# A change to a kernel

A Trainium2 kernel in raw Bass. Each change is traced through the code before it is run; then its result is given, and at the end why.

## The inputs

From the reference program:

~~~python
kernel_name = 'mk_rec_standalone_d1_rec_r8_06926e'
_drawn_inputs = setup_inputs
def setup_inputs(seed: int=0):
    np.random.seed(seed)
    _w = jnp.asarray
    def _rec_inputs():
        import jax
        import jax.numpy as jnp
        _rk = jax.random.key(seed)
        r_inputs = -0.000292821 + 1.00034 * jax.random.normal(jax.random.fold_in(_rk, 1), (1024, 32, 64), jnp.float32)
        return r_inputs
    r_inputs = _rec_inputs()
    def _L0_rec_setup():
        import jax, jax.numpy as jnp
        import numpy as np
        B, F_SIZE, DIM = (256, 32, 64)
        LAYER_SIZES = (128, 128)
        def _cin_forward(inputs, Ws, bs):
            batch, _, dim = inputs.shape
            x0 = inputs
            h = inputs
            finals = []
            n_layers = len(Ws)
            for i in range(n_layers):
                H = h.shape[1]
                M = x0.shape[1]
                z = jnp.einsum('bhd,bmd->bhmd', h, x0).reshape(batch, H * M, dim)
                out = jnp.einsum('bcd,oc->bod', z, Ws[i]) + bs[i][None, :, None]
                out = jax.nn.relu(out)
                size = Ws[i].shape[0]
                if i != n_layers - 1:
                    h = out[:, :size // 2, :]
                    finals.append(out[:, size // 2:, :])
                else:
                    finals.append(out)
            result = jnp.concatenate(finals, axis=1)
            return jnp.sum(result, axis=-1)
        key = jax.random.key(seed)
        k1, k2, k3 = jax.random.split(key, 3)
        inputs = jax.random.normal(k1, (B, F_SIZE, DIM), dtype=jnp.float32)
        W0 = jax.random.normal(k2, (128, F_SIZE * F_SIZE), dtype=jnp.float32) * 0.03
        b0 = jnp.zeros((128,), dtype=jnp.float32)
        W1 = jax.random.normal(k3, (128, 64 * F_SIZE), dtype=jnp.float32) * 0.03
        b1 = jnp.zeros((128,), dtype=jnp.float32)
        return {'inputs': inputs, 'W0': W0, 'b0': b0, 'W1': W1, 'b1': b1}
    _L0_rec_all = _L0_rec_setup()
    _L0_rec_in = {k: v for k, v in _L0_rec_all.items() if k in ('W0', 'b0', 'W1', 'b1')}
    del _L0_rec_all
    return {'r_inputs': r_inputs, 'L0_rec_W0': _L0_rec_in['W0'], 'L0_rec_b0': _L0_rec_in['b0'], 'L0_rec_W1': _L0_rec_in['W1'], 'L0_rec_b1': _L0_rec_in['b1']}
def setup_inputs(seed=0):
    import zlib
    import numpy as np
    out = dict(_drawn_inputs(seed))
    spreads = {'L0_rec_b0': (0.0, 0.1), 'L0_rec_b1': (0.0, 0.1)}
    factors = {}
    for name, (base, spread) in spreads.items():
        noise = np.random.default_rng([zlib.crc32(name.encode()), seed]).standard_normal(out[name].shape)
        drawn = base * np.exp(spread * noise) if base else spread * noise
        out[name] = jnp.asarray(drawn.astype(out[name].dtype))
    for name, factor in factors.items():
        out[name] = (out[name] * factor).astype(out[name].dtype)
    return out
~~~

## The kernel

This version passes the check below.

~~~python
from contextlib import ExitStack
import concourse.bass as bass
from concourse import mybir
F32 = mybir.dt.float32
F32R = mybir.dt.float32r
ALU = mybir.AluOpType
ACT = mybir.ActivationFunctionType
AX_X = mybir.AxisListType.X
P = 128
N = 512
H = 64
DIM = 64
BPC = N // DIM
BODY = 4
LEAD = 3
RING = 4
GPC = 5
SPLIT1 = 3
SPLIT0 = (2, 1, 2, 1)
assert LEAD < BODY and (BODY * GPC) % RING == 0
PAIRS = 40
COPY1, COPY2, COPY3 = [(0, 0, 40)], [(40, 0, 24), (104, 24, 16)], [(64, 0, 40)]
def past(count, n):
    return not isinstance(count, int) or count >= n
def build(nc, fields, spread, w0, w0swap, w1, takes, b0, b1, outT):
    S = fields.shape[1]
    CHUNKS = S // N
    BATCH = S // DIM
    assert CHUNKS % BODY == 0
    with ExitStack() as ctx:
        def sb(name, shape, dt=F32):
            return ctx.enter_context(nc.sbuf_tensor(name, shape, dt))
        def ps(name, shape):
            return ctx.enter_context(nc.psum_tensor(name, shape, F32))
        def sem(name):
            return ctx.enter_context(nc.semaphore(name))
        qv = sb("qv", [P, BODY, 5, N])
        au = sb("au", [P, 2, 2, N])
        z = sb("z", [P, RING, 4, N])
        zh = sb("zh", [P, RING, SPLIT1, N], F32R)
        zl = sb("zl", [P, RING, SPLIT1, N], F32R)
        pair_h = sb("pair_h", [P, 2, N], F32R)
        pair_l = sb("pair_l", [P, N], F32R)
        h = sb("h", [H, 2, N])
        p_sb = sb("p_sb", [P, 2, 4, N])
        r1 = sb("r1", [P, N])
        staged_w1 = p_sb[:, 1].rearrange("p i n -> p (i n)").rearrange("p (s o) -> p s o", o=P)
        staged = z[:, RING - 1].rearrange("p s n -> p (s n)").rearrange("p (s o) -> p s o", o=P)
        staged_w0, staged_w0swap = staged[:, 0:5], staged[:, 5:10]
        w0f = sb("w0f", [P, 5, P])
        w0h = sb("w0h", [P, 5, P], F32R)
        w0l = sb("w0l", [P, 5, P], F32R)
        wuv_low = sb("wuv_low", [P, P])
        wuv = sb("wuv", [P, P], F32R)
        w1f = sb("w1f", [P, 4, P])
        w1h = sb("w1h", [P, 16, P], F32R)
        w1l = sb("w1l", [P, 16, P], F32R)
        takes_sb = sb("takes_sb", [P, 2])
        b0_sb = sb("b0_sb", [P, 1])
        b1_sb = sb("b1_sb", [P, 1])
        sum0 = sb("sum0", [P, BATCH + BODY * BPC])
        sum1 = sb("sum1", [P, BATCH])
        p_ps = ps("p_ps", [P, 4, N])
        au_ps = ps("au_ps", [P, 2, N])
        out0 = ps("out0", [P, N])
        out1 = ps("out1", [P, N])
        w0_loaded = sem("w0_loaded")
        w1_loaded = sem("w1_loaded")
        qv_loaded = [sem(f"qv_loaded{s}") for s in range(BODY)]
        au_loaded = [sem(f"au_loaded{s}") for s in range(BODY)]
        w0f_ready = sem("w0f_ready")
        w0h_ready = sem("w0h_ready")
        w0l_ready = sem("w0l_ready")
        w1h_ready = sem("w1h_ready")
        w1l_ready = sem("w1l_ready")
        au_ready = sem("au_ready")
        z_ready = sem("z_ready")
        zh_ready = sem("zh_ready")
        zl1_ready = sem("zl1_ready")
        zl0_pool_ready = sem("zl0_pool_ready")
        zl0_ready = sem("zl0_ready")
        pair_ready = sem("pair_ready")
        pair_h_ready = sem("pair_h_ready")
        pair_l_ready = sem("pair_l_ready")
        group_done = sem("group_done")
        layer0_done = sem("layer0_done")
        h_ready = sem("h_ready")
        p_spread = [sem(f"p_spread{s}") for s in range(2)]
        p_ready = sem("p_ready")
        r1_ready = sem("r1_ready")
        sum0_ready = sem("sum0_ready")
        sum1_ready = sem("sum1_ready")
        stored = sem("stored")
        block = ctx.enter_context(nc.Block())
        def is_last(c, n=1):
            return isinstance(c, int) and c >= CHUNKS - n
        def leads(c):
            return LEAD + (min(c, CHUNKS - LEAD) if isinstance(c, int) else c)
        def group1(c, j):
            return 4 * c + leads(c) + j
        def slot1(c, k, j):
            return (group1(c, j) if isinstance(c, int) else k * GPC + LEAD + j) % RING
        def group0(c):
            return c if isinstance(c, int) and c < LEAD else c * GPC + 4 - 4 * LEAD
        def slot0(c, k):
            return (group0(c) if isinstance(c, int) else k * GPC + 4 - 4 * LEAD) % RING
        def run(eng, chunk):
            for k in range(BODY):
                chunk(k, k)
            with eng.Fori(BODY, CHUNKS - BODY, BODY) as base:
                for k in range(BODY):
                    chunk(base + k, k)
            for k in range(BODY):
                chunk(CHUNKS - BODY + k, k)
        def next_(k, n=1):
            return (k + n) % BODY
        @block.sync
        def _(sp):
            def load_au(c, k):
                if past(c, 2):
                    sp.wait_ge(au_ready, c - 1)
                sp.dma_start(au[:, k % 2], spread[0:2, :, bass.ds(c * N, N)].rearrange("a p n -> p a n")).then_inc(au_loaded[k], 16)
            def load_qv(c, k):
                if past(c, BODY):
                    sp.wait_ge(z_ready, (c - BODY) * GPC + LEAD + 4)
                sp.dma_start(qv[:, k, 0:4], bass.AP(fields.tensor, c * N, [[0, 16], [4 * S, 8], [S, 4], [1, N]])).then_inc(qv_loaded[k], 16)
                sp.dma_start(qv[:, k, 4], spread[2, :, bass.ds(c * N, N)]).then_inc(qv_loaded[k], 16)
            def spread_h(c, k):
                sp.wait_ge(h_ready, c + 1)
                for i in range(4):
                    sp.dma_start(p_sb[:, k % 2, i], h[i:H:4, k % 2].unsqueeze(1).to_broadcast([H // 4, 8, N])).then_inc(p_spread[k % 2], 16)
            def chunk(c, k):
                if not past(c, LEAD):
                    load_qv(c, k)
                if not is_last(c):
                    load_au(c + 1, next_(k))
                if isinstance(c, int) and c == 3:
                    sp.wait_ge(w1l_ready, 1)
                if past(c, 2):
                    spread_h(c - 2, next_(k, -2))
                if past(c, LEAD):
                    load_qv(c, k)
            sp.dma_start(staged_w0, w0).then_inc(w0_loaded, 16)
            sp.dma_start(staged_w0swap, w0swap).then_inc(w0_loaded, 16)
            load_au(0, 0)
            run(sp, chunk)
            spread_h(CHUNKS - 2, BODY - 2)
            spread_h(CHUNKS - 1, BODY - 1)
            sp.wait_ge(sum0_ready, CHUNKS)
            sp.wait_ge(sum1_ready, CHUNKS)
            sp.dma_start(outT[0:64, :], sum0[H:P, 0:BATCH]).then_inc(stored, 16)
            sp.dma_start(outT[64:192, :], sum1[:, :]).then_inc(stored, 16)
            sp.wait_ge(stored, 32)
        @block.scalar
        def _(act):
            act.dma_start(takes_sb[:], takes).then_inc(w0_loaded, 16)
            act.dma_start(b0_sb[:], b0).then_inc(w0_loaded, 16)
            def fetch(c, k):
                act.wait_ge(au_loaded[k], 16 * (c // BODY + 1))
                if past(c, 1):
                    act.wait_ge(pair_l_ready, 2 * c)
                nc.scalar.activation(au_ps[:], au[:, k % 2], ACT.Copy).then_inc(au_ready, 1)
            def high(group, slot, split):
                act.wait_ge(z_ready, group + 1)
                nc.scalar.activation(zh[:, slot, 0:split], z[:, slot, 0:split], ACT.Copy).then_inc(zh_ready, 1)
            def high1(c, k, i):
                high(group1(c, i), slot1(c, k, i), SPLIT1)
            def high0(c, k):
                high(group0(c), slot0(c, k), SPLIT0[k])
            def high_pair(c):
                act.wait_ge(pair_ready, c + 1)
                if past(c, 1):
                    act.wait_ge(layer0_done, c)
                nc.scalar.activation(pair_h[:], au_ps[:], ACT.Copy).then_inc(pair_h_ready, 1)
            def relu_h(c, k):
                act.wait_ge(layer0_done, c + 1)
                nc.scalar.activation(h[:, k % 2], out0[0:H], ACT.Relu, bias=b0_sb[0:H]).then_inc(h_ready, 1)
            def fetch_p(c, k, half):
                if half == 0:
                    act.wait_ge(p_spread[k % 2], 4 * 16 * (c // 2 + 1))
                if past(c, 1):
                    act.wait_ge(z_ready, group1(c - 1, 2 * half + 1) + 1)
                some = slice(2 * half, 2 * half + 2)
                nc.scalar.activation(p_ps[:, some], p_sb[:, k % 2, some], ACT.Copy).then_inc(p_ready, 1)
            def sums0(c):
                for b in range(BPC):
                    row = out0[H:P, b * DIM:(b + 1) * DIM]
                    last = nc.scalar.activation(row, row, ACT.Relu, bias=b0_sb[H:P],
                                                accum_out=sum0[H:P, bass.ds(c * BPC + b, 1)])
                last.then_inc(sum0_ready, 1)
            def relu1(c):
                act.wait_ge(group_done, group1(c, 3) + 1)
                if past(c, 1):
                    act.wait_ge(sum1_ready, c)
                nc.scalar.activation(r1[:], out1[:], ACT.Relu, bias=b1_sb[:]).then_inc(r1_ready, 1)
            fetch(0, 0)
            act.wait_ge(w0f_ready, 1)
            nc.scalar.activation(w0h[:], w0f[:], ACT.Copy).then_inc(w0h_ready, 1)
            high0(0, 0)
            high_pair(0)
            fetch(1, 1)
            high0(1, 1)
            relu_h(0, 0)
            high_pair(1)
            sums0(0)
            fetch(2, 2)
            high0(2, 2)
            act.wait_ge(w1_loaded, 3 * 16)
            nc.scalar.activation(w1h[:], staged_w1, ACT.Copy).then_inc(w1h_ready, 1)
            relu_h(1, 1)
            sums0(1)
            high_pair(2)
            fetch_p(0, 0, 0)
            fetch_p(0, 0, 1)
            def chunk(c, k):
                high1(c, k, 0)
                if not is_last(c, LEAD):
                    fetch(c + LEAD, next_(k, LEAD))
                if past(c, 1):
                    relu1(c - 1)
                high1(c, k, 1)
                if not is_last(c):
                    fetch_p(c + 1, next_(k), 0)
                if not is_last(c, 2):
                    relu_h(c + 2, next_(k, 2))
                high1(c, k, 2)
                high1(c, k, 3)
                if not is_last(c, 2):
                    sums0(c + 2)
                if not is_last(c, LEAD):
                    high0(c + LEAD, next_(k, LEAD))
                    high_pair(c + LEAD)
                if not is_last(c):
                    fetch_p(c + 1, next_(k), 1)
            run(act, chunk)
            relu1(CHUNKS - 1)
        @block.gpsimd
        def _(pool):
            pool.wait_ge(qv_loaded[0], 2 * 16)
            for dst, src in ((staged_w1, w1), (b1_sb[:], b1), (w1f[:], w1.rearrange("p (i j) o -> p i j o", i=4)[:, :, 3])):
                pool.dma_start(dst, src).then_inc(w1_loaded, 16)
            def low0(c, k):
                if SPLIT0[k] > 1:
                    slot = slot0(c, k)
                    pool.wait_ge(zh_ready, group0(c) + 1)
                    nc.gpsimd.tensor_tensor(zl[:, slot, 1], z[:, slot, 1], zh[:, slot, 1].bitcast(F32), ALU.subtract).then_inc(zl0_pool_ready, 1)
            low0(0, 0)
            low0(1, 1)
            low0(2, 2)
            def chunk(c, k):
                for i in range(4):
                    slot = slot1(c, k, i)
                    pool.wait_ge(zh_ready, group1(c, i) + 1)
                    nc.gpsimd.tensor_tensor(zl[:, slot], z[:, slot, 0:SPLIT1], zh[:, slot].bitcast(F32), ALU.subtract).then_inc(zl1_ready, 1)
                if not is_last(c, LEAD):
                    low0(c + LEAD, next_(k, LEAD))
            run(pool, chunk)
        @block.vector
        def _(dve):
            def products0(c, k):
                slot = slot0(c, k)
                dve.wait_ge(qv_loaded[k], 2 * 16 * (c // BODY + 1))
                dve.wait_ge(au_ready, c + 1)
                if past(c, LEAD):
                    dve.wait_ge(group_done, group0(c) - RING + 1)
                nc.vector.tensor_tensor(z[:, slot, 0:3], au_ps[:, 0].unsqueeze(1).to_broadcast([P, 3, N]), qv[:, k, 0:3], ALU.mult).then_inc(z_ready, 1)
            def products_pair(c, k):
                dve.wait_ge(z_ready, group0(c) + 1)
                nc.vector.tensor_tensor(au_ps[:], au_ps[:], qv[:, k, 3:5], ALU.mult).then_inc(pair_ready, 1)
            def products1(c, k, i):
                slot = slot1(c, k, i)
                if i % 2 == 0:
                    dve.wait_ge(p_ready, 2 * c + i // 2 + 1)
                if past(group1(c, i), RING):
                    dve.wait_ge(group_done, group1(c, i) - RING + 1)
                nc.vector.tensor_tensor(z[:, slot], p_ps[:, i].unsqueeze(1).to_broadcast([P, 4, N]), qv[:, k, 0:4], ALU.mult).then_inc(z_ready, 1)
            def low0(c, k):
                slot = slot0(c, k)
                dve.wait_ge(zh_ready, group0(c) + 1)
                nc.vector.tensor_tensor(zl[:, slot, 0], z[:, slot, 0], zh[:, slot, 0].bitcast(F32), ALU.subtract).then_inc(zl0_ready, 1)
            def low_pair(c):
                dve.wait_ge(pair_h_ready, c + 1)
                nc.vector.tensor_tensor(pair_h[64:64 + PAIRS, 1], au_ps[64:64 + PAIRS, 1], pair_h[64:64 + PAIRS, 1].bitcast(F32), ALU.subtract).then_inc(pair_l_ready, 1)
                nc.vector.tensor_tensor(pair_l[:], au_ps[:, 0], pair_h[:, 0].bitcast(F32), ALU.subtract).then_inc(pair_l_ready, 1)
            def sums1(c):
                dve.wait_ge(r1_ready, c + 1)
                nc.vector.tensor_reduce(sum1[:, bass.ds(c * BPC, BPC)], r1[:].rearrange("p (b d) -> p b d", d=DIM), AX_X, ALU.add).then_inc(sum1_ready, 1)
            dve.wait_ge(w0_loaded, 4 * 16)
            nc.vector.tensor_tensor(w0f[:], staged_w0, staged_w0swap, ALU.add).then_inc(w0f_ready, 1)
            dve.wait_ge(w0h_ready, 1)
            nc.vector.tensor_tensor(w0l[:], w0f[:], w0h[:].bitcast(F32), ALU.subtract).then_inc(w0l_ready, 1)
            dve.wait_ge(w0l_ready, 1)
            nc.vector.tensor_scalar(wuv_low[:], w0l[:, 4].bitcast(F32), takes_sb[:, 1:2], None, ALU.mult).then_inc(w0l_ready, 1)
            dve.wait_ge(w0l_ready, 2)
            nc.vector.scalar_tensor_tensor(wuv[:], w0h[:, 4].bitcast(F32), takes_sb[:, 0:1], wuv_low[:], ALU.mult, ALU.add).then_inc(w0l_ready, 1)
            products0(0, 0)
            products_pair(0, 0)
            low0(0, 0)
            low_pair(0)
            products0(1, 1)
            products_pair(1, 1)
            low0(1, 1)
            low_pair(1)
            products0(2, 2)
            products_pair(2, 2)
            dve.wait_ge(w1h_ready, 1)
            nc.vector.tensor_tensor(w1l[:], staged_w1, w1h[:].bitcast(F32), ALU.subtract).then_inc(w1l_ready, 1)
            low0(2, 2)
            low_pair(2)
            def chunk(c, k):
                products1(c, k, 0)
                if past(c, 1) and not is_last(c, 2):
                    low0(c + 2, next_(k, 2))
                    low_pair(c + 2)
                products1(c, k, 1)
                products1(c, k, 2)
                products1(c, k, 3)
                if past(c, 1):
                    sums1(c - 1)
                if not is_last(c, LEAD):
                    products0(c + LEAD, next_(k, LEAD))
                    products_pair(c + LEAD, next_(k, LEAD))
            run(dve, chunk)
            sums1(CHUNKS - 1)
        @block.tensor
        def _(pe):
            def contract1(c, k, i):
                slot = slot1(c, k, i)
                if i == 0 and past(c, 1):
                    pe.wait_ge(r1_ready, c)
                pe.wait_ge(zh_ready, group1(c, i) + 1)
                for j in range(SPLIT1):
                    nc.tensor.matmul(out1[:], w1h[:, 4 * i + j], zh[:, slot, j], start=i == 0 and j == 0, stop=False)
                    nc.tensor.matmul(out1[:], w1l[:, 4 * i + j], zh[:, slot, j], start=False, stop=False)
                nc.tensor.matmul(out1[:], w1f[:, i], z[:, slot, 3], start=False, stop=False)
                pe.wait_ge(zl1_ready, 4 * c + i + 1)
                for j in range(SPLIT1):
                    last = nc.tensor.matmul(out1[:], w1h[:, 4 * i + j], zl[:, slot, j], start=False, stop=i == 3 and j == SPLIT1 - 1)
                last.then_inc(group_done, 1)
            def contract0(c, k):
                slot = slot0(c, k)
                if past(c, 1):
                    pe.wait_ge(h_ready, c)
                    pe.wait_ge(sum0_ready, c)
                pe.wait_ge(zh_ready, group0(c) + 1)
                for j in range(SPLIT0[k]):
                    nc.tensor.matmul(out0[:], w0h[:, j], zh[:, slot, j], start=j == 0, stop=False)
                    nc.tensor.matmul(out0[:], w0l[:, j], zh[:, slot, j], start=False, stop=False)
                for j in range(SPLIT0[k], 3):
                    nc.tensor.matmul(out0[:], w0f[:, j], z[:, slot, j], start=False, stop=False)
                pe.wait_ge(pair_h_ready, c + 1)
                nc.tensor.matmul(out0[:], w0h[:, 3], pair_h[:, 0], start=False, stop=False)
                nc.tensor.matmul(out0[:], w0l[:, 3], pair_h[:, 0], start=False, stop=False)
                pe.wait_ge(zl0_ready, c + 1)
                if SPLIT0[k] > 1:
                    pe.wait_ge(zl0_pool_ready, c // 2 + 1)
                for j in range(SPLIT0[k]):
                    last = nc.tensor.matmul(out0[:], w0h[:, j], zl[:, slot, j], start=False, stop=False)
                last.then_inc(group_done, 1)
                pe.wait_ge(pair_l_ready, 2 * (c + 1))
                nc.tensor.matmul(out0[:], w0h[:, 3], pair_l[:], start=False, stop=False)
                nc.tensor.matmul(out0[:], wuv[:], pair_h[:, 1], start=False, stop=True).then_inc(layer0_done, 1)
            pe.wait_ge(w0h_ready, 1)
            pe.wait_ge(w0l_ready, 3)
            for c in range(LEAD):
                contract0(c, c)
            pe.wait_ge(w1_loaded, 3 * 16)
            pe.wait_ge(w1h_ready, 1)
            pe.wait_ge(w1l_ready, 1)
            def chunk(c, k):
                for i in range(4):
                    contract1(c, k, i)
                if not is_last(c, LEAD):
                    contract0(c + LEAD, next_(k, LEAD))
            run(pe, chunk)
def kernel(r_inputs, L0_rec_W0, L0_rec_b0, L0_rec_W1, L0_rec_b1):
    import numpy as np
    import concourse.bacc as bacc
    from concourse.bass_utils import run_bass_kernel_spmd
    x = np.asarray(r_inputs)
    B, M, D = x.shape
    fields = np.ascontiguousarray(np.transpose(x, (1, 0, 2))).reshape(M, B * D)
    pairs = np.array([(4 * k + i, 4 * k + j) for k in range(4) for i in range(4) for j in range(i, 4)])
    s, i, mb = (t.reshape(-1) for t in np.meshgrid(np.arange(4), np.arange(4), np.arange(8), indexing="ij"))
    block = np.where(s < 3, (mb + s + 1) % 8, 4 + mb % 4)
    fa = (4 * block + i)[:, None]
    fq = 4 * mb[:, None] + np.arange(4)[None, :]
    w0t = np.concatenate([np.asarray(L0_rec_W0).T, np.zeros((1, 128), np.float32)], axis=0)
    uv = np.zeros((P, 2), int)
    rows = np.full((P, 5), 1024)
    swapped = np.full((P, 5), 1024)
    rows[:, 0:4] = fa * 32 + fq
    swapped[:, 0:4] = np.where(block[:, None] != mb[:, None], fq * 32 + fa, 1024)
    takes = np.zeros((P, 2), np.float32)
    for part, copy in ((0, COPY1), (1, COPY2), (0, COPY3)):
        for first, pair, n in copy:
            u, v = pairs[pair:pair + n, 0], pairs[pair:pair + n, 1]
            uv[first:first + n] = pairs[pair:pair + n]
            rows[first:first + n, 4] = u * 32 + v
            swapped[first:first + n, 4] = np.where(u != v, v * 32 + u, 1024)
            takes[first:first + n, part] = 1
    w1 = np.asarray(L0_rec_W1).reshape(128, 16, 4, 8, 4).transpose(1, 3, 2, 4, 0).reshape(128, 16, 128)
    spread = fields[np.stack([fa[:, 0], uv[:, 0], uv[:, 1]])]
    arrays = {"fields": fields, "spread": spread, "w0": w0t[rows], "w0swap": w0t[swapped], "w1": w1, "takes": takes,
              "b0": np.asarray(L0_rec_b0).reshape(128, 1), "b1": np.asarray(L0_rec_b1).reshape(128, 1)}
    arrays = {name: np.ascontiguousarray(a) for name, a in arrays.items()}
    nc = bacc.Bacc("TRN2", target_bir_lowering=False, num_devices=1)
    args = [nc.dram_tensor(name, a.shape, mybir.dt.from_np(a.dtype), kind="ExternalInput").ap() for name, a in arrays.items()]
    outT = nc.dram_tensor("outT", (192, B), F32, kind="ExternalOutput").ap()
    build(nc, *args, outT)
    res = run_bass_kernel_spmd(nc, [arrays], core_ids=[0])
    return np.ascontiguousarray(res.results[0]["outT"].T)
~~~

## The check

Each version is built for the chip and then run in the instruction-level simulator with its race detector on. The run must end, and the outputs must be finite and agree with the reference within bounds. A version can fail by a data race, a semaphore race, a deadlock, NaN or inf, wrong values, a read of memory that it has not written, or a refusal by the build. The simulator fills memory that was never written with NaN and refuses most reads of bytes that still belong to an earlier tile.

## Change 1, to the kernel above

~~~diff
--- before.py
+++ after.py
@@ -16,7 +16,7 @@
 RING = 4
 GPC = 5
 SPLIT1 = 3
-SPLIT0 = (2, 1, 2, 1)
+SPLIT0 = (2, 1, 1, 1)
 assert LEAD < BODY and (BODY * GPC) % RING == 0
 PAIRS = 40
 COPY1, COPY2, COPY3 = [(0, 0, 40)], [(40, 0, 24), (104, 24, 16)], [(64, 0, 40)]
~~~

### Trace

1. One hunk. `SPLIT0 = (2, 1, 2, 1)` becomes `(2, 1, 1, 1)`, so entry k = 2 drops from 2 to 1. The readers are `high0` (width of the `zh` copy), the Pool `low0` (guard and its increment of `zl0_pool_ready`), and `contract0` (three loops over j, and the guarded wait on `zl0_pool_ready`). No shape, bank or tile size changes: `zh` and `zl` are sized by `SPLIT1`.

2. Operands for c = 2, k = 2, slot 2. `high0` now writes `zh[:, 2, 0:1]`. PE reads `zh[:, 2, 0]`, and `range(1, 3)` sends j = 1, 2 through `w0f[:, j], z[:, slot, j]`, both float32. Is `z[:, 2, 1]` written and ordered before PE? `products0` writes `z[:, slot, 0:3]` and increments `z_ready`; `high` waits `z_ready` at group + 1; PE waits `zh_ready` at `group0(c) + 1`. The chain holds. `w0f` is ready because PE waits `w0h_ready`, whose producer waits `w0f_ready`. Values also stay sound: column 1 is a full float32 product instead of the three split terms. Closed.

3. Low part for k = 2. The loop `for j in range(SPLIT0[k])` reads only `zl[:, 2, 0]`, which the vector `low0` writes and `zl0_ready` covers with `pe.wait_ge(zl0_ready, c + 1)`. Nothing reads `zl[:, 2, 1]` in this contraction, so dropping the Pool write leaves no unwritten read. `last` is still bound, so `group_done` is still incremented for each group. Closed.

4. Count of `zl0_pool_ready`. Its only producer is the Pool line under `if SPLIT0[k] > 1:`. Before the change it fired for k = 0 and k = 2: chunks 0, 2, 4, giving 1, 2, 3. Now it fires only for k = 0: chunk 0 gives 1, chunk 4 gives 2, chunk 8 gives 3. The consumer is `pe.wait_ge(zl0_pool_ready, c // 2 + 1)`, unchanged. For c = 0 it asks 1, which is met. For c = 1, 2, 3 the guard skips it. For c = 4 it asks 4 // 2 + 1 = 3, while Pool has produced only 2 after `low0(4, 0)`. Suspicion: can the third increment, from `low0(8, 0)`, arrive while PE stands at c = 4?

5. PE's position. `contract0(4, 0)` is issued at the end of PE chunk 1, in the static prologue. CHUNKS = 65536 / 512 = 128. Completed groups by then: 0, 1, 2 from the lead; 3 to 6 for layer 1 of chunk 0; `group0(3)` = 15 + 4 - 12 = 7; `group1(1, j)` = 4 + 4 + j = 8 to 11. `group_done` is 12. Group 12 is `group0(4)` = 20 - 8, whose increment comes after the blocked wait, as does `layer0_done` reaching 5.

6. What runs ahead. In chunk 2 `group1(2, j)` is 8 + 5 + j = 13 to 16. ACT runs `high1(2, 2, 0)`, then `high1(2, 2, 1)`, then `relu_h(4, 0)`, which waits `layer0_done` at 5; it is 4. ACT stops no later than there, with `zh_ready` at most 15. The vector engine also meets `products1(2, 2, 3)`, which asks `group_done` at 16 - 4 + 1 = 13 against 12.

7. Pool in turn. It needs `zh_ready` at 16 for `group1(2, 2)` = 15, and ACT has given at most 15, so Pool stops in chunk 2. `low0(8, 0)` lies at the end of Pool chunk 5 and asks `zh_ready` at `group0(8) + 1` = 40 - 8 + 1 = 33. It cannot be reached without PE passing c = 4. The cycle is PE to Pool to ACT to PE, and it does not depend on timing.

8. Other places. The epilogue and Fori waits have the same mismatch (c = 124 asks 63, production would be 32), but they are never reached. `zl0_pool_ready` has a single incrementing engine, so no other increment can meet its waits. Before the stall, the only altered accesses are those of steps 2 and 3, both ordered; no race or NaN comes from them. The assertion on LEAD, BODY and GPC is untouched, and no operand becomes illegal.

9. Weighing. The data path of the narrowed split is sound, but the divisor 2 in the Pool wait still counts two split chunks per body of four. The first unmet wait is at chunk 4, certain on every schedule. The forecast is a hang, with PE waiting for 3 on `zl0_pool_ready` that stays at 2 or less.

Verdict before the run: it deadlocks (chance of passing: 2 in 100).

### Result

The version deadlocked.

~~~text
DeadlockException: Deadlock detected!
simulate(): machine quiescent with 33 timeline(s) still parked — deadlock:
  core 0 I-1040: parked on SemWait { wait: SyncWait { sync_type: semaphore, id: 117, ant_name: Some("zh_ready"), wait_mode: sem_ge_imm, wait_value: Some(16), wait_reg: None }, receive_overhead_ns: 35 }
  core 0 I-1282: parked on SemWait { wait: SyncWait { sync_type: semaphore, id: 124, ant_name: Some("group_done"), wait_mode: sem_ge_imm, wait_value: Some(13), wait_reg: None }, receive_overhead_ns: 7 }
  core 0 I-153: parked on SemWait { wait: SyncWait { sync_type: semaphore, id: 126, ant_name: Some("h_ready"), wait_mode: sem_ge_reg, wait_value: None, wait_reg: Some("SP_tmp_87") }, receive_overhead_ns: 0 }
[cut]
~~~

## Trying a fix

Step 4 already found the fault: `zl0_pool_ready` is asked for 3 at chunk 4 after two increments. The message's `group_done` 13 matches step 6, and `zh_ready` 16 matches step 7. The PE's own wait likely lies in the cut. The divisor must count one split chunk per body.

~~~diff
--- before.py
+++ after.py
@@ -354,5 +354,5 @@
                 pe.wait_ge(zl0_ready, c + 1)
                 if SPLIT0[k] > 1:
-                    pe.wait_ge(zl0_pool_ready, c // 2 + 1)
+                    pe.wait_ge(zl0_pool_ready, c // BODY + 1)
                 for j in range(SPLIT0[k]):
                     last = nc.tensor.matmul(out0[:], w0h[:, j], zl[:, slot, j], start=False, stop=False)
~~~

Only k = 0 splits, so c is a multiple of 4 whenever the wait is issued. It asks 1 at c = 0, 2 at c = 4 and 32 at c = 124, which are exactly Pool's increments. Inside `Fori`, `c // BODY` already serves `qv_loaded`. Slot reuse still goes through `group_done`, and column 1 for k = 2 takes the ordered full float32 path. The small remaining risk is an ordering that the dropped wait gave silently; none shows in the code. Chance of passing: 95 in 100.

The patched version passed the check.

The run confirms the new target at all the guarded chunks, on the simulator only, since the patched version was not run on a chip. The patch cures the fault and gives up neither the narrowed split nor any overlap. "Only k = 0 splits" is false: every chunk splits column 0, and k = 0 alone also splits column 1. The place of PE's wait in the message was a guess at left-out lines. `c // BODY + 1` must be mended again if a later `SPLIT0` has more than one entry above 1.

## Why change 1 failed

The rule comes from the code: a wait whose target is a formula of c holds only while the guarded increment fires as often as the formula counts. Before the change, entries 0 and 2 of `SPLIT0` were both above 1, so Pool incremented at every even chunk, and that protected `c // 2 + 1`.

A chip would be harmed too: the wait can never be met, and the Trainium skill's page on debugging hangs lists unsatisfiable semaphore waits as a cause (not run).

The trace in hindsight. The forecast was right. Step 4 decided it, and steps 5 to 7 closed the escape through a later increment. One detail of step 8 is false: the epilogue has no wait on `zl0_pool_ready`, because its only `contract0` is `contract0(127, 3)`, where `SPLIT0[3]` is 1 and the guard skips the wait; the wait for c = 124 comes from chunk 121, inside the Fori. The forecast does not rest on it. The patched version passed with only that wait's target changed, in line with steps 2 and 3, which found the narrowed data path sound. The numbers for c = 124 in the failing version, 63 against 32, recount correctly but were not reached.

To carry over. When a table entry turns a guarded increment on or off, recount the semaphore over the chunks and compare it with every wait whose target is a formula, here `c // 2 + 1`, that fixes how often the guard is true.
